# A change to a kernel

A Trainium2 kernel in Tile for eight cores. Each change is traced through the code before it is run; then its result is given, and at the end why.

## The inputs

From the reference program:

~~~python
kernel_name = 'mk_conv_seq_d2_conv_nchw256_b52492'
def setup_float32(seed: int = 0):
    np.random.seed(seed)
    _w = jnp.asarray
    def _rec_inputs():
        import jax
        import jax.numpy as jnp
        _gk = jax.random.key(0)
        x = -0.0005207 + 1.001 * jax.random.normal(jax.random.fold_in(_gk, 1), (2, 256, 64, 64), jnp.float32)
        return x
    x = _rec_inputs()
    def _L0_conv_setup():
        import jax, jax.numpy as jnp
        import numpy as np
        C = 256
        NUM_HEADS = 4
        REDUCTION = 4
        RED = C // REDUCTION
        HEAD_DIM = RED // NUM_HEADS
        SCALE = HEAD_DIM ** (-0.5)
        LN_EPS = 1e-05
        key = jax.random.key(0)
        ks = jax.random.split(key, 9)
        B, H, W = (2, 64, 64)
        x = jax.random.normal(ks[0], (B, C, H, W), dtype=jnp.float32)
        norm_w = jnp.ones((C,), jnp.float32)
        norm_b = jnp.zeros((C,), jnp.float32)
        qkv_w = jax.random.normal(ks[1], (3 * RED, C), jnp.float32) * C ** (-0.5)
        out_w = jax.random.normal(ks[2], (C, RED), jnp.float32) * RED ** (-0.5)
        conv1_w = jax.random.normal(ks[3], (C // 2, C), jnp.float32) * C ** (-0.5)
        conv1_b = jax.random.normal(ks[4], (C // 2,), jnp.float32) * 0.01
        conv2_w = jax.random.normal(ks[5], (1, C // 2), jnp.float32) * (C // 2) ** (-0.5)
        conv2_b = jax.random.normal(ks[6], (1,), jnp.float32) * 0.01
        gamma = jnp.ones((1,), jnp.float32) * 0.5
        return {'x': x, 'norm_w': norm_w, 'norm_b': norm_b, 'qkv_w': qkv_w, 'out_w': out_w, 'conv1_w': conv1_w, 'conv1_b': conv1_b, 'conv2_w': conv2_w, 'conv2_b': conv2_b, 'gamma': gamma}
    _L0_conv_all = _L0_conv_setup()
    _L0_conv_in = {k: v for k, v in _L0_conv_all.items() if k in ('norm_w', 'norm_b', 'qkv_w', 'out_w', 'conv1_w', 'conv1_b', 'conv2_w', 'conv2_b', 'gamma', )}
    del _L0_conv_all
    def _L1_conv_setup():
        import jax, jax.numpy as jnp
        import numpy as np
        HEADS = 4
        key = jax.random.key(0)
        ks = jax.random.split(key, 5)
        return {'x': jax.random.normal(ks[0], (2, 256, 64, 64), dtype=jnp.float32), 'w_qkv': jax.random.normal(ks[1], (768, 256), dtype=jnp.float32) * 0.02, 'b_qkv': jax.random.normal(ks[2], (768,), dtype=jnp.float32) * 0.02, 'w_out': jax.random.normal(ks[3], (256, 256), dtype=jnp.float32) * 0.02, 'b_out': jax.random.normal(ks[4], (256,), dtype=jnp.float32) * 0.02}
    _L1_conv_all = _L1_conv_setup()
    _L1_conv_in = {k: v for k, v in _L1_conv_all.items() if k in ('w_qkv', 'b_qkv', 'w_out', 'b_out', )}
    del _L1_conv_all
    return {
        "x": x,
        "L0_conv_norm_w": _L0_conv_in["norm_w"],
        "L0_conv_norm_b": _L0_conv_in["norm_b"],
        "L0_conv_qkv_w": _L0_conv_in["qkv_w"],
        "L0_conv_out_w": _L0_conv_in["out_w"],
        "L0_conv_conv1_w": _L0_conv_in["conv1_w"],
        "L0_conv_conv1_b": _L0_conv_in["conv1_b"],
        "L0_conv_conv2_w": _L0_conv_in["conv2_w"],
        "L0_conv_conv2_b": _L0_conv_in["conv2_b"],
        "L0_conv_gamma": _L0_conv_in["gamma"],
        "L1_conv_w_qkv": _L1_conv_in["w_qkv"],
        "L1_conv_b_qkv": _L1_conv_in["b_qkv"],
        "L1_conv_w_out": _L1_conv_in["w_out"],
        "L1_conv_b_out": _L1_conv_in["b_out"],
    }
def setup_inputs():
    return {k: jnp.asarray(v).astype(jnp.bfloat16) for k, v in setup_float32(0).items()}
~~~

## The kernel

This version passes the check below. Parts that the changes do not touch are left out, as marked.

~~~python
from concourse import bass, mybir
from concourse.dve_ops import TENSOR_TENSOR_REDUCE
from concourse.masks import make_identity
from concourse.kernels.custom_comms.mesh import tile_mesh_allgather_device
BF = mybir.dt.bfloat16
I32 = mybir.dt.int32
F32 = mybir.dt.float32
ACT = mybir.ActivationFunctionType
ALU = mybir.AluOpType
AX = mybir.AxisListType
GROUPS = [list(range(8))]
K0_NORM2 = 100.0 / 16
Q0_MAX = 7.2
QK1_MAX = 3.0
class InOrder:
    def __init__(self, tc, engine):
        self._tc, self._engine = tc, engine
    def __getattr__(self, name):
        f = getattr(self._engine, name)
        def call(*a, **k):
            return self._tc.keep_in_program_order(f(*a, **k))
        return call
def input_shard_spec():
    return {}
def kernel(tc, ins, outs):
# ... lines 26 to 29 left out
    outr = out.rearrange("b (j p) h w -> b p j (h w)", p=128)
    with tc.sbuf_pool(name="const", bufs=1) as cp:
# ... lines 32 to 35 left out
      ):
# ... lines 37 to 39 left out
        def misc(shape, dt, name):
            return pp.tile(shape, dt, name=name, tag="misc", bufs=2)
        xall = dp.tile([128, 8, 2, 512], BF, name="xall")
        xown = dp.tile([128, 2, 512], BF, name="xown")
        def xch(b, j):
            return xall[:, j, :, :] if b == 0 else xown[:]
        def load_chunk(b, j):
            off = ((pid + j) % 8) * 512 if j else pid * 512
            nc.sync.dma_start(out=xch(b, j), in_=xr[b, :, :, bass.ds(off, 512)])
        wq0 = dp.tile([96, 2, 256], BF, name="wq0")
        nc.scalar.dma_start(out=wq0[:], in_=ins["L0_conv_qkv_w"].rearrange("(t p) c -> p t c", p=96))
        nwb = dp.tile([96, 256], BF, name="nwb")
        nc.scalar.dma_start(out=nwb[:], in_=ins["L0_conv_norm_w"][:].partition_broadcast(96))
        nbb = dp.tile([96, 256], BF, name="nbb")
# ... lines 54 to 57 left out
        ident = cp.tile([128, 128], BF, name="ident")
        make_identity(nc, ident[:])
        onec = cp.tile([128, 1], BF, name="onec")
        dve.memset(onec[:], 1.0)
        mhalf = cp.tile([128, 4], F32, name="mhalf")
        nc.gpsimd.memset(mhalf[:], -0.5)
        zero = dp.tile([128, 512], BF, name="zero")
        dve.memset(zero[:], 0.0)
        def keep_clock(n):
            pw = pp.tile([128, 2, 512], F32, name="s", tag="s", bufs=2)
            for i in range(n):
                pe.matmul(pw[:, i % 2, :], zero[:, 0:128], zero[:], start=True, stop=True)
        keep_clock(9)
        gam = cp.tile([128, 1], BF, name="gam")
        ow0 = dp.tile([128, 2, 64], BF, name="ow0")
        c1 = dp.tile([128, 256], BF, name="c1")
        b1 = cp.tile([128, 1], BF, name="b1")
        w2 = cp.tile([128, 1], BF, name="w2")
        b2 = cp.tile([128, 1], BF, name="b2")
        wqk = dp.tile([128, 3, 2, 256], BF, name="wqk")
        bq1 = cp.tile([128, 3, 2], BF, name="bq1")
        wo = dp.tile([128, 2, 4, 2, 64], BF, name="wo")
        bo = cp.tile([128, 2], BF, name="bo")
        def late_loads():
            ld = nc.sync.dma_start
            ld(out=gam[:], in_=ins["L0_conv_gamma"][:].partition_broadcast(128))
            ld(out=ow0[:], in_=ins["L0_conv_out_w"].rearrange("(t p) r -> p t r", p=128))
# ... lines 85 to 94 left out
            for dup in range(2):
                for t in range(2):
                    ld(out=wo[:, t, :, dup, :], in_=ins["L1_conv_w_out"][128 * t:128 * t + 128, :].rearrange("p (h r) -> p h r", h=4))
            ld(out=bo[:], in_=ins["L1_conv_b_out"].rearrange("(t p) -> p t", p=128))
        w1 = dp.tile([96, 2, 256], F32, name="w1")
        wm = cp.tile([96, 2], F32, name="wm")
        wc = dp.tile([96, 2, 256], BF, name="wc")
        wT = cp.tile([128, 2, 193], BF, name="wT")
        dve.memset(wT[:, :, 128:129], 1.0 / 256)
        kT0 = dp.tile([128, 8, 512], BF, name="kT0")
        v00 = dp.tile([128, 32, 4, 17], BF, name="v00")
        pay0 = dp.tile([128, 784], BF, name="kv1")
        gat0 = dp.tile([128, 8, 784], BF, name="kv1g")
        qT = [dp.tile([128, 3, 512], BF, name=f"qT{b}") for b in range(2)]
        stg = [dp.tile([128, 4, 4, 32], BF, name=f"stg{i}") for i in range(3)]
        qb = [dp.tile([128, 512], BF, name=f"qb{b}") for b in range(2)]
        n2 = dp.tile([128, 36, 4], F32, name="n2")
        lim = dp.tile([128, 7], F32, name="lim")
        met = dp.tile([128, 7], F32, name="met")
        padm = dp.tile([96, 4, 32], BF, name="padm")
        hm4 = dp.tile([128, 4], F32, name="hm4")
        hm = cp.tile([128, 3], F32, name="hm")
        def kdst(b, j):
            return kT0[:, j, :] if b == 0 else pay0[:, 0:512]
        def vdst(b, j):
            return v00[:, 4 * j:4 * j + 4, :, :] if b == 0 else pay0[:, 512:784].rearrange("p (k h d) -> p k h d", k=4, h=4)
        def k_l0(b, mt):
            i, k = divmod(mt, 4)
            return kT0[:, i, 128 * k:128 * k + 128] if b == 0 else gat0[:, i, 128 * k:128 * k + 128]
        def v_l0(b, mt, h):
            i, k = divmod(mt, 4)
            return v00[:, mt, h, :] if b == 0 else gat0[:, i, 512 + 68 * k + 17 * h:512 + 68 * k + 17 * h + 17]
        for i in range(3):
            dve.memset(stg[i][:], 0.0)
        dve.memset(padm[:], 0.0)
        dve.memset(v00[:, :, :, 16:17], 0.25)
        dve.memset(vdst(1, 0)[:, :, :, 16:17], 0.25)
        dve.tensor_reduce(hm4[:], ident[:].rearrange("p (h d) -> p h d", h=4), axis=AX.X, op=ALU.add)
        dve.tensor_copy(hm[:, 1:3], hm4[:].rearrange("p (a e) -> p e a", a=2)[:, 1, :])
        dve.tensor_add(hm[:, 0:1], hm4[:, 0:1], hm4[:, 2:3])
        qlo = cp.tile([128, 3], F32, name="qlo")
        qhi = cp.tile([128, 3], F32, name="qhi")
        dve.tensor_scalar_mul(qlo[:], hm[:], -Q0_MAX)
        dve.tensor_scalar_mul(qhi[:], hm[:], Q0_MAX)
        for t in range(2):
            dve.custom_op(TENSOR_TENSOR_REDUCE, out=w1[:, t, :], in0=wq0[:, t, :], in1=nwb[:], s0=0.0, s1=1.0, accum_out=wm[:, t:t + 1])
        dve.tensor_scalar_mul(wm[:], wm[:], 1.0 / 256)
        for t in range(2):
            dve.tensor_scalar(wc[:, t, :], w1[:, t, :], wm[:, t:t + 1], None, op0=ALU.subtract)
        xsq00 = wp.tile([128, 2, 512], BF, name="xsq", bufs=2)
        act.activation(xsq00[:], xch(0, 0), ACT.Square)
        pt = misc([128, 2, 192], BF, "pt")
        for ct in range(2):
            for t in range(2):
                pe.transpose(pt[:, ct, 96 * t:96 * t + 96], wc[:, t, 128 * ct:128 * ct + 128], ident[:96, :96])
        bcol = dp.tile([96, 2], F32, name="bcol")
        bcolb = dp.tile([96, 2], BF, name="bcolb")
        bqc = cp.tile([128, 1], F32, name="bqc")
        brow = cp.tile([128, 64], F32, name="brow")
        def bias(t):
            dve.custom_op(TENSOR_TENSOR_REDUCE, out=w1[:, t, :], in0=wq0[:, t, :], in1=nbb[:], s0=0.0, s1=1.0, accum_out=bcol[:, t:t + 1])
            dve.tensor_copy(bcolb[:, t:t + 1], bcol[:, t:t + 1])
        bias(0)
        dve.tensor_copy(padm[0:64, :, 0:16], ident[0:64, 0:64].rearrange("p (h d) -> p h d", h=4))
        dve.tensor_copy(wT[:, :, 0:128], pt[:, :, 64:192])
        dve.tensor_copy(wT[:, :, 129:193], pt[:, :, 0:64])
        def bias_q():
            pb = pp.tile([128, 1], F32, name="pbq", tag="acc", bufs=2)
            pe.matmul(pb[:], padm[:].rearrange("p h e -> p (h e)"), bcolb[:, 0:1], start=True, stop=True)
            dve.tensor_copy(bqc[:], pb[:])
        def bias_v():
            bb = dp.tile([96, 128], BF, name="bb")
            dve.tensor_copy(bb[:], bcol[:, 1:2].to_broadcast([96, 128]))
            pb = misc([128, 96], F32, "pb")
            pe.matmul(pb[:], bb[:], ident[:96, :96], start=True, stop=True)
            dve.tensor_copy(brow[:], pb[:, 32:96])
        def squares(xc):
            xsq = wp.tile([128, 2, 512], BF, name="xsq", bufs=2)
            dve.tensor_mul(xsq[:], xc, xc)
            return xsq
        def project(dst, xc, blks, cols):
            for i, blk in enumerate(blks):
                for ct in range(2):
                    pe.matmul(dst[:, i, :], xc[:, ct, 128 * blk:128 * blk + 128], wT[:, ct, cols], start=(ct == 0), stop=(ct == 1))
        def stats(xc, xsq):
            pst = misc([128, 4, 2], F32, "pst")
            for i, src in enumerate((xc, xsq)):
                for blk in range(4):
                    for ct in range(2):
                        pe.matmul(pst[:, blk, i:i + 1], src[:, ct, 128 * blk:128 * blk + 128], wT[:, ct, 128:129], start=(ct == 0), stop=(ct == 1))
            sx = wp.tile([128, 4], F32, name="sx")
            dve.tensor_copy(sx[:], pst[:, :, 0])
            msq = wp.tile([128, 4], F32, name="msq")
            dve.scalar_tensor_tensor(msq[:], sx[:], 16.0, sx[:], op0=ALU.mult, op1=ALU.mult)
            var = wp.tile([128, 4], F32, name="var")
            dve.scalar_tensor_tensor(var[:], pst[:, :, 1], 16.0, msq[:], op0=ALU.mult, op1=ALU.subtract)
            dve.tensor_scalar(var[:], var[:], 0.0, 16e-5, op0=ALU.max, op1=ALU.add)
            rst = wp.tile([128, 4], F32, name="rst", bufs=3)
            nc.gpsimd.tensor_tensor(rst[:], var[:], mhalf[:], op=ALU.pow)
            r2 = wp.tile([128, 4], F32, name="r2", bufs=3)
            nc.gpsimd.tensor_mul(r2[:], rst[:], rst[:])
            return rst, r2
        def scaled(dst, src, rst, lo=0, n=4):
            dve.tensor_mul(dst, src.rearrange("p k (h d) -> p k h d", h=4),
                           rst[:, lo:lo + n].unsqueeze(2).unsqueeze(3).to_broadcast([128, n, 4, 16]))
        def key_norms(pkv, n):
            kc = wp.tile([128, n, 64], BF, name=f"kc{n}", bufs=1)
            dve.tensor_copy(kc[:], pkv[:, :, 0:64])
            sq = wp.tile([128, n, 64], BF, name=f"ksq{n}", bufs=1)
            dve.tensor_mul(sq[:], kc[:], kc[:])
            nraw = wp.tile([128, n, 4], F32, name=f"nraw{n}")
            dve.tensor_reduce(nraw[:], sq[:].rearrange("p k (h d) -> p k h d", h=4), axis=AX.X, op=ALU.add)
            return nraw
        def key_scales(nraw, rst, r2, dst, lo=0, n=4):
            dve.tensor_mul(dst, nraw[:], r2[:, lo:lo + n].unsqueeze(2).to_broadcast([128, n, 4]))
            fk = wp.tile([128, n, 4], F32, name=f"fk{n}")
            dve.scalar_tensor_tensor(fk[:], dst, K0_NORM2, rst[:, lo:lo + n].unsqueeze(2).to_broadcast([128, n, 4]), op0=ALU.is_le, op1=ALU.mult)
            return fk
        def staged_keys(dst, pkv, fk, n=4):
            dve.tensor_mul(dst, pkv[:, :, 0:64].rearrange("p k (h d) -> p k h d", h=4), fk[:].unsqueeze(3).to_broadcast([128, n, 4, 16]))
        def turned(i, tag="misc"):
            pt = pp.tile([128, 512], BF, name="ptk", tag=tag, bufs=2)
            for blk in range(4):
                pe.transpose(pt[:, 128 * blk:128 * blk + 128], stg[i][:, blk, :, :].rearrange("p h d -> p (h d)"), ident[:])
            return pt
        def biased(b, pt):
            dve.tensor_scalar(qb[b][:], pt[:], 4.0, bqc[:, 0:1], op0=ALU.mult, op1=ALU.add)
        def masked(b, e):
            dve.tensor_scalar(qT[b][:, e, :], qb[b][:], qhi[:, e:e + 1], qlo[:, e:e + 1], op0=ALU.min, op1=ALU.max)
        KV = slice(0, 128)
        QC = slice(129, 193)
        def first_chunk():
            xc = xch(0, 0)
            rst, r2 = stats(xc, xsq00)
            pq = pp.tile([128, 4, 64], F32, name="pq0", tag="acc", bufs=2)
            project(pq, xc, range(4), QC)
            pkv = misc([128, 4, 128], F32, "pkv")
            project(pkv, xc, range(4), KV)
            bias_q()
            xsq01 = wp.tile([128, 2, 512], BF, name="xsq", bufs=2)
            act.activation(xsq01[:], xch(0, 1), ACT.Square)
            nraw = key_norms(pkv, 4)
            pend1 = stats(xch(0, 1), xsq01)
            keep_clock(5)
            scaled(stg[0][:, :, :, 0:16], pq[:], rst)
            ptq = turned(0, "acc")
            fk = key_scales(nraw, rst, r2, n2[:, 0:4, :])
            staged_keys(stg[1][:, :, :, 0:16], pkv, fk)
            biased(0, ptq)
            keep_clock(3)
            ptk = turned(1)
            act.copy(kdst(0, 0), ptk[:])
            masked(0, 0)
            masked(0, 1)
            masked(0, 2)
            scaled(vdst(0, 0)[:, :, :, 0:16], pkv[:, :, 64:128], rst)
            return pend1
        def chunk_gen(j, done=None):
            xc = xch(0, j)
            xsq = None if done else squares(xc)
            pkv = misc([128, 4, 128], F32, "pkv")
            project(pkv[:, 0:2, :], xc, (0, 1), KV)
            yield
            project(pkv[:, 2:4, :], xc, (2, 3), KV)
            nraw = key_norms(pkv, 4)
            yield
            rst, r2 = done or stats(xc, xsq)
            yield
            fk = key_scales(nraw, rst, r2, n2[:, 4 * j:4 * j + 4, :])
            staged_keys(stg[1][:, :, :, 0:16], pkv, fk)
            scaled(vdst(0, j)[:, :, :, 0:16], pkv[:, :, 64:128], rst)
            yield
            ptk = turned(1)
            dve.tensor_copy(kdst(0, j), ptk[:])
        def own1_gen():
            xc = xch(1, 0)
            xsq = squares(xc)
            yield
            rst, r2 = stats(xc, xsq)
            yield
            pq = misc([128, 4, 64], F32, "pq0")
            project(pq, xc, range(4), QC)
            scaled(stg[0][:, :, :, 0:16], pq[:], rst)
            yield
            for half in range(2):
                pkv = misc([128, 2, 128], F32, "pkv")
                project(pkv, xc, (2 * half, 2 * half + 1), KV)
                fk = key_scales(key_norms(pkv, 2), rst, r2, n2[:, 32 + 2 * half:34 + 2 * half, :], 2 * half, 2)
                staged_keys(stg[2][:, 2 * half:2 * half + 2, :, 0:16], pkv, fk, 2)
                scaled(vdst(1, 0)[:, 2 * half:2 * half + 2, :, 0:16], pkv[:, :, 64:128], rst, 2 * half, 2)
                yield
            ptk = turned(2)
            dve.tensor_copy(kdst(1, 0), ptk[:])
            yield
            share0()
            yield
            ptq = turned(0)
            biased(1, ptq)
            yield
            for e in range(3):
                masked(1, e)
            yield
        def share0():
            with tc.collective(replica_groups=GROUPS, shared_outs=[gat0[:]], sems=1) as cc:
                (recv,) = cc.sems
                n = cc.remote_dma_broadcast_einops(gat0[:], pay0[:], remote_sem=recv, repeat="R p f -> S p R f")
                cc.wait_inc(recv, n, acquire=[gat0[:]])
        flag = cp.tile([1, 1], I32, name="flag")
        o0 = {}
        acc0 = {}
        def s_l0(b, mt, hp):
            s = pp.tile([128, 2, 512], F32, name="s", tag="s", bufs=2)
            if hp == 0:
                pe.matmul(s[:, 0, 0:192], zero[:, 0:128], zero[:, 0:192], start=True, stop=True)
            for e in range(2):
                r = slice(0, 128) if hp else slice(64 * e, 64 * e + 64)
                pe.matmul(s[:, e, :], k_l0(b, mt)[r, :], qT[b][r, 1 + e if hp else 0, :], start=True, stop=True)
            return s
        def exp_(s, scale):
            p = wp.tile([128, 2, 512], BF, name="p", tag="p", bufs=4)
            act.activation(p[:], s[:], ACT.Exp, scale=scale)
            return p
        def av_l0(b, mt, hp, p):
            if mt == 0 and hp == 0:
                acc0[b] = pp.tile([128, 4, 4, 17], F32, name="acc0", tag="acc", bufs=2)
# ... lines 320 to 325 left out
            if mt == 31 and hp == 1:
                rs = wp.tile([128, 4, 4], F32, name="rs0")
                dve.reciprocal(rs[:], acc[:, :, :, 16])
                on = wp.tile([128, 4, 4, 16], F32, name="on0")
                dve.tensor_mul(on[:], acc[:, :, :, 0:16], rs[:].unsqueeze(3).to_broadcast([128, 4, 4, 16]))
                o0[b] = on
        owT = cp.tile([64, 2, 128], BF, name="owT")
        c1T = cp.tile([128, 2, 128], BF, name="c1T")
        wqT = cp.tile([128, 3, 2, 2, 128], BF, name="wqT")
        woT = cp.tile([128, 4, 2, 128], BF, name="woT")
        bvrow = cp.tile([128, 256], F32, name="bvrow")
        def turn_weights(*jobs):
            for dst, srcs in jobs:
                pt = misc([128, 2, 128], BF, "ptw")
                for k, src in enumerate(srcs):
                    pe.transpose(pt[:, k, :], src, ident[:])
                dve.tensor_copy(dst, pt[:])
                yield
        def weights0():
            dve.tensor_scalar_mul(ow0[:], ow0[:], gam[:, 0:1])
            yield
            pt = misc([64, 2, 128], BF, "pto")
            for t in range(2):
                pe.transpose(pt[:, t, :], ow0[:, t, :], ident[:])
            dve.tensor_copy(owT[:], pt[:])
            yield
            bias(1)
            yield from turn_weights((c1T[:], [c1[:, 128 * t:128 * t + 128] for t in range(2)]))
            bias_v()
        def weights1():
            wf = wqT[:].rearrange("p s q t o -> p (s q t) o")
            yield from turn_weights(*((wf[:, 2 * sq:2 * sq + 2, :], [wqk[:, sq // 2, sq % 2, 128 * t:128 * t + 128] for t in range(2)])
                                      for sq in range(6)))
            bvb = dp.tile([128, 2, 128], BF, name="bvb")
            dve.tensor_copy(bvb[:], bq1[:, 2, :].unsqueeze(2).to_broadcast([128, 2, 128]))
            yield
            pbv = misc([128, 256], F32, "pbv")
            for q in range(2):
                pe.matmul(pbv[:, 128 * q:128 * q + 128], bvb[:, q, :], ident[:], start=True, stop=True)
            dve.tensor_copy(bvrow[:], pbv[:])
        def weights2():
            wof = woT[:].rearrange("p h t c -> p (h t) c")
            yield from turn_weights(*((wof[:, 2 * h:2 * h + 2, :], [wo[:, t, h, :, :].rearrange("p e r -> p (e r)") for t in range(2)])
                                      for h in range(4)))
        dyn = {}
        def dyn_gen(b):
            pd = misc([128, 512], F32, "pd")
            for ct in range(2):
                pe.matmul(pd[:], c1T[:, ct, :], xch(b, 0)[:, ct, :], start=(ct == 0), stop=(ct == 1))
            d1 = wp.tile([128, 512], BF, name="d1", bufs=1)
            dve.tensor_scalar(d1[:], pd[:], b1[:, 0:1], 0.0, op0=ALU.add, op1=ALU.max)
            yield
            pdy = misc([128, 4], F32, "pdy")
            for blk in range(4):
                pe.matmul(pdy[:, blk:blk + 1], d1[:, 128 * blk:128 * blk + 128], w2[:], start=True, stop=True)
            dy = wp.tile([128, 4], F32, name="dy")
            dve.tensor_scalar(dy[:], pdy[:], b2[:, 0:1], None, op0=ALU.add)
            dyn[b] = dy
        x1 = [dp.tile([128, 2, 512], BF, name=f"x1{b}") for b in range(2)]
        q1 = [dp.tile([128, 2, 512], BF, name=f"q1{b}") for b in range(2)]
        pay = [dp.tile([128, 2064], BF, name=f"pay{b}") for b in range(2)]
        qs = [dp.tile([128, 8, 2, 8, 8], BF, name=f"qs{b}") for b in range(2)]
        qr = [dp.tile([128, 8, 2, 8, 8], BF, name=f"qr{b}") for b in range(2)]
        gat = [dp.tile([128, 8, 2064], BF, name=f"gat{b}") for b in range(2)]
        def l1_init(b):
            nc.gpsimd.memset(pay[b][:, 1024:2064].rearrange("p (k h d) -> p k h d", k=4, h=4)[:, :, :, 64:65], 1.0)
        def l0_out(b):
            ob = wp.tile([128, 4, 64], BF, name="ob")
            on = o0[b][:].rearrange("p k h d -> p k (h d)")
            dve.tensor_add(on, on, brow[:].unsqueeze(1).to_broadcast([128, 4, 64]))
            dve.tensor_mul(ob[:], on, dyn[b][:].unsqueeze(2).to_broadcast([128, 4, 64]))
            yield
            pt = misc([64, 512], BF, "pto0")
            for blk in range(4):
                pe.transpose(pt[:, 128 * blk:128 * blk + 128], ob[:, blk, :], ident[:])
            oT = wp.tile([64, 512], BF, name="oT0")
            dve.tensor_copy(oT[:], pt[:])
            yield
            for t in range(2):
                px = misc([128, 512], F32, "px")
                pe.matmul(px[:], owT[:, t, :], oT[:], start=True, stop=False)
                pe.matmul(px[:], ident[:], xch(b, 0)[:, t, :], start=False, stop=True)
                yield
                th = wp.tile([128, 512], F32, name="th", bufs=1)
                act.activation(th[:], px[:], ACT.Tanh, scale=0.5)
                dve.tensor_scalar(x1[b][:, t, :], th[:], 0.5, 0.5, op0=ALU.mult, op1=ALU.add)
                yield
        def l1_proj(b):
            for q in range(2):
                pk = misc([128, 512], F32, "pk")
                for ct in range(2):
                    pe.matmul(pk[:], wqT[:, 1, q, ct, :], x1[b][:, ct, :], start=(ct == 0), stop=(ct == 1))
                    if ct == 0:
                        yield
                dve.tensor_scalar(pay[b][:, 512 * q:512 * q + 512], pk[:], QK1_MAX, -QK1_MAX, op0=ALU.min, op1=ALU.max)
                yield
            wv = wqT[:, 2]
            pv4 = pay[b][:, 1024:2064].rearrange("p (k h d) -> p k h d", k=4, h=4)
            for k2 in range(2):
                pv = misc([128, 2, 256], F32, "pv")
                for kk in range(2):
                    blk = 2 * k2 + kk
                    for ct in range(2):
                        pe.matmul(pv[:, kk, :].rearrange("p (q o) -> p q o", q=2), x1[b][:, ct, 128 * blk:128 * blk + 128],
                                         wv[:, :, ct, :], start=(ct == 0), stop=(ct == 1))
                dve.tensor_add(pv4[:, 2 * k2:2 * k2 + 2, :, 0:64], pv[:].rearrange("p k (h d) -> p k h d", h=4),
                                     bvrow[:].rearrange("p (h d) -> p h d", h=4).unsqueeze(1).to_broadcast([128, 2, 4, 64]))
                yield
            for q in range(2):
                pq = misc([128, 512], F32, "pq")
                for ct in range(2):
                    pe.matmul(pq[:], wqT[:, 0, q, ct, :], x1[b][:, ct, :], start=(ct == 0), stop=(ct == 1))
                    if ct == 0:
                        yield
                dve.tensor_scalar(qs[b][:, :, q, :, :].rearrange("p S i o -> p o S i"),
                                        pq[:].rearrange("p (o S i) -> p o S i", o=8, S=8), bq1[:, 0, q:q + 1], QK1_MAX, op0=ALU.add, op1=ALU.min)
                dve.tensor_scalar(qs[b][:, :, q, :, :], qs[b][:, :, q, :, :], -QK1_MAX, None, op0=ALU.max)
                yield
            with tc.collective(replica_groups=GROUPS, shared_outs=[gat[b][:], qr[b][:]], sems=1) as cc:
                (recv,) = cc.sems
                i1 = cc.remote_dma_broadcast_einops(gat[b][:], pay[b][:], remote_sem=recv, repeat="R p f -> S p R f")
                i2 = cc.remote_dma_broadcast_einops(qr[b][:].rearrange("p R q i o -> p R (q i o)"), qs[b][:].rearrange("p S q i o -> p S (q i o)"),
                                                    remote_sem=recv, rearrange="R p S f -> S p R f")
                cc.wait_inc(recv, i1 + i2, acquire=[gat[b][:], qr[b][:]])
        def l1_recv(b):
            for q in range(2):
                dve.tensor_copy(q1[b][:, q, :].rearrange("p (i R o) -> p i R o", i=8, R=8),
                                      qr[b][:, :, q, :, :].rearrange("p R i o -> p i R o"))
        acc1 = {}
        ob1 = {}
        def s_l1(b, nb, m2):
            s = pp.tile([128, 2, 2, 2, 128], F32, name="s", tag="s", bufs=2)
            for q in range(2):
                for m in range(2):
                    r, blk = divmod(2 * m2 + m, 4)
                    for e in range(2):
                        w = slice(64 * e, 64 * e + 64)
                        pe.matmul(s[:, e, q, m, :], gat[b][w, r, 512 * q + 128 * blk:512 * q + 128 * blk + 128],
                                  q1[b][w, q, 128 * nb:128 * nb + 128], start=True, stop=True)
            return s
        def av_l1(b, nb, m2, p):
            if m2 == 0:
                acc1[b, nb] = pp.tile([128, 4, 65], F32, name="acc1", tag="acc", bufs=2)
            acc = acc1[b, nb]
            for m in range(2):
                r, blk = divmod(2 * m2 + m, 4)
# ... lines 472 to 477 left out
                                  start=(m2 == 0 and m == 0 and h == 0), stop=(m2 == 15 and m == 1), skip_group_check=True)
            if m2 == 15:
                rs = wp.tile([128, 4], F32, name="rs1")
                dve.reciprocal(rs[:], acc[:, :, 64])
                ob1[b, nb] = wp.tile([128, 4, 64], BF, name="ob1", bufs=2)
                dve.tensor_mul(ob1[b, nb][:], acc[:, :, 0:64], rs[:].unsqueeze(2).to_broadcast([128, 4, 64]))
        def l1_out(b, nb):
            ob = ob1[b, nb]
            last = (b, nb) == (1, 1)
            W = 257 if last else 256
            y = wp.tile([128, W], BF, name="ylast" if last else "y", bufs=1 if last else 2)
            yv = y[:, 0:256].rearrange("p (t n) -> p t n", t=2)
            for e in range(2):
                w = slice(64 * e, 64 * e + 64)
                py = misc([128, 2, 64], F32, "py")
                for t in range(2):
                    for h in range(4):
                        pe.matmul(py[:, t, :], woT[w, h, t, :], ob[w, h, :], start=(h == 0), stop=(h == 3))
                if last and e == 0:
                    bad = wp.tile([128, 7], F32, name="bad", bufs=1)
                    dve.tensor_tensor(bad[:], met[:], lim[:], op=ALU.is_ge)
                    dve.tensor_reduce(y[:, 256:257], bad[:], axis=AX.X, op=ALU.max)
                for t in range(2):
                    dve.scalar_tensor_tensor(yv[:, t, w], py[:, t, :], bo[:, t:t + 1], x1[b][:, t, 128 * nb + 64 * e:128 * nb + 64 * e + 64],
                                             op0=ALU.add, op1=ALU.add)
                yield
            yg = wp.tile([128, 8, W], BF, name="yglast" if last else "yg", bufs=1 if last else 2)
            tile_mesh_allgather_device(tc, yg[:], y[:], "R p f -> S p R f", replica_groups=GROUPS)
            for t in range(2):
                nc.sync.dma_start(out=outr[b, :, t, :].rearrange("p (r n) -> p r n", r=8)[:, :, 128 * nb:128 * nb + 128],
                                  in_=yg[:, :, 128 * t:128 * t + 128])
            if last:
                yield
                pf = misc([1, 8], F32, "pf")
                pe.matmul(pf[:], onec[:], yg[:, :, 256:257].rearrange("p r o -> p (r o)"), start=True, stop=True)
                nbad = wp.tile([1, 1], F32, name="nbad")
                dve.tensor_reduce(nbad[:], pf[:], axis=AX.X, op=ALU.add)
                dve.tensor_copy(flag[:], nbad[:])
        def checks(cols):
            for c in cols:
                src = {0: n2[:].rearrange("p k h -> p (k h)"), 1: qb[0][:], 2: qb[1][:], 3: pay[0][:, 0:1024], 4: pay[1][:, 0:1024],
                       5: qs[0][:].rearrange("p S q i o -> p (S q i o)"), 6: qs[1][:].rearrange("p S q i o -> p (S q i o)")}[c]
                dve.tensor_reduce(met[:, c:c + 1], src, axis=AX.X, op=ALU.max, apply_absolute_value=True)
                dve.memset(lim[:, c:c + 1], K0_NORM2 if c == 0 else Q0_MAX if c < 3 else QK1_MAX)
                yield
        groups = []
        for b in range(2):
            for mt in range(32):
                for hp in range(2):
                    groups.append((lambda b=b, mt=mt, hp=hp: s_l0(b, mt, hp), lambda p, b=b, mt=mt, hp=hp: av_l0(b, mt, hp, p), 1.0))
        for b in range(2):
            for nb in range(4):
                for m2 in range(16):
                    groups.append((lambda b=b, nb=nb, m2=m2: s_l1(b, nb, m2), lambda p, b=b, nb=nb, m2=m2: av_l1(b, nb, m2, p), 0.125))
        fill = {}
        def at(g, f):
            fill.setdefault(g, []).append(f)
        def spread(g, gen, steps=(1,)):
            def piece(g, i):
                def f():
                    if next(gen, at) is not at:
                        n = g + steps[min(i, len(steps) - 1)]
                        fill.setdefault(n, []).append(piece(n, i + 1))
                return f
            at(g, piece(g, 0))
        def chain(*gens):
            for gen in gens:
                yield from gen
                yield
        at(0, late_loads)
        pend1 = first_chunk()
        chunk1 = chunk_gen(1, pend1)
        spread(0, chunk1, (1, 2, 1))
        for j in range(2, 8):
            spread(8 * j - 14, chunk_gen(j), (2, 2, 3, 2))
        spread(6, own1_gen(), (2, 8, 8, 8, 5, 1, 10, 1))
        spread(21, chain(weights0(), dyn_gen(0)), (2, 6, 2, 14, 2, 6))
        spread(63, weights1(), (1,))
        spread(105, weights2(), (3,))
        spread(84, chain(dyn_gen(1)))
        for b in range(2):
            at(60 + 64 * b, lambda b=b: l1_init(b))
            spread(70 + 64 * b, chain(l0_out(b), l1_proj(b)), (2,))
        spread(115, checks((0, 1, 2, 3, 5)), (4,))
        spread(200, checks((4, 6)), (4,))
        at(118, lambda: l1_recv(0))
        at(184, lambda: l1_recv(1))
        for b in range(2):
            for nb in range(4):
                if (b, nb) != (1, 3):
                    spread(129 + 64 * b + 16 * (nb + 1), (lambda b, nb: (yield from l1_out(b, nb)))(b, nb), (1, 1, 20) if (b, nb) == (1, 1) else (1,))
        N = len(groups)
        ss = {g: groups[g][0]() for g in range(2)}
        next(chunk1)
        for g in range(N):
            p = exp_(ss.pop(g), groups[g][2])
# ... lines 574 to 581 left out
      with tc.If(unsafe > 0):
# ... lines 583 to 586 left out
        ):
            pe, dve, act = nc.tensor, nc.vector, nc.scalar
            stg = [dp.tile([128, 4, 4, 32], BF, name=f"stgs{i}") for i in range(2)]
            for i in range(2):
                dve.memset(stg[i][:], 0.0)
            for b in range(2):
                xs = dp.tile([128, 2, 4096], BF, name="xs")
                nc.sync.dma_start(out=xs[:], in_=xr[b])
                x1s = dp.tile([128, 2, 4096], BF, name="x1s")
                qa = dp.tile([128, 3, 4096], BF, name="qa")
                ka = dp.tile([128, 4096], BF, name="ka")
                va = dp.tile([128, 32, 4, 17], BF, name="va")
                dya = dp.tile([128, 32], F32, name="dya")
                dve.memset(va[:, :, :, 16:17], 0.25)
                qT[b] = qa
                def attend(acc, h, scores, scale, values):
                    S = wp.tile([128, 4096], F32, name="S", bufs=1)
                    for i in range(8):
                        ps = pp.tile([128, 512], F32, name="fs", tag="fs", bufs=2)
                        scores(ps, i)
                        dve.tensor_copy(S[:, 512 * i:512 * i + 512], ps[:])
                    mx = wp.tile([128, 1], F32, name="mx")
                    dve.tensor_reduce(mx[:], S[:], axis=AX.X, op=ALU.max)
                    dve.tensor_scalar_mul(mx[:], mx[:], -scale)
                    P = wp.tile([128, 4096], BF, name="P", bufs=1)
                    act.activation(P[:], S[:], ACT.Exp, scale=scale, bias=mx[:, 0:1])
                    for i in range(8):
                        pt = pp.tile([128, 4, 128], BF, name="ft", tag="ft", bufs=2)
                        for k in range(4):
                            m = 4 * i + k
                            pe.transpose(pt[:, k, :], P[:, 128 * m:128 * m + 128], ident[:])
                        PT = wp.tile([128, 4, 128], BF, name="PT")
                        dve.tensor_copy(PT[:], pt[:])
# ... lines 620 to 622 left out
                for j in range(8):
                    xc = xs[:, :, 512 * j:512 * j + 512]
                    rst, _ = stats(xc, squares(xc))
                    pq = misc([128, 4, 64], F32, "pq0")
                    project(pq, xc, range(4), QC)
                    scaled(stg[0][:, :, :, 0:16], pq[:], rst)
                    ptq = turned(0)
                    qf = wp.tile([128, 512], F32, name="qf")
                    dve.tensor_scalar(qf[:], ptq[:], 4.0, bqc[:, 0:1], op0=ALU.mult, op1=ALU.add)
                    for e in range(3):
                        dve.tensor_scalar_mul(qa[:, e, 512 * j:512 * j + 512], qf[:], hm[:, e:e + 1])
                    pkv = misc([128, 4, 128], F32, "pkv")
                    project(pkv, xc, range(4), KV)
                    scaled(stg[1][:, :, :, 0:16], pkv[:, :, 0:64], rst)
                    scaled(va[:, 4 * j:4 * j + 4, :, 0:16], pkv[:, :, 64:128], rst)
                    ptk = turned(1)
                    dve.tensor_copy(ka[:, 512 * j:512 * j + 512], ptk[:])
                    pd = misc([128, 512], F32, "pd")
                    for ct in range(2):
                        pe.matmul(pd[:], c1T[:, ct, :], xc[:, ct, :], start=(ct == 0), stop=(ct == 1))
                    d1 = wp.tile([128, 512], BF, name="d1", bufs=1)
# ... lines 644 to 648 left out
                with tc.For_i(0, 32, 1) as i:
                    qt = wp.tile([128, 3, 128], BF, name="qt")
                    dve.tensor_copy(qt[:], qa[:, :, bass.ds(i * 128, 128)])
                    xt = wp.tile([128, 2, 128], BF, name="xt")
                    dve.tensor_copy(xt[:], xs[:, :, bass.ds(i * 128, 128)])
                    dy = wp.tile([128, 1], F32, name="dy1")
                    dve.tensor_copy(dy[:], dya[:, bass.ds(i, 1)])
                    acc = pp.tile([128, 4, 17], F32, name="accs", tag="acc", bufs=1)
                    for h in range(4):
                        w, e = {0: (slice(0, 64), 0), 2: (slice(64, 128), 0), 1: (slice(0, 128), 1), 3: (slice(0, 128), 2)}[h]
                        def scores(ps, m):
                            pe.matmul(ps[:], qt[w, e, :], ka[w, 512 * m:512 * m + 512], start=True, stop=True)
                        attend(acc, h, scores, 1.0, lambda m, h: va[:, m, h, :])
                    rs = wp.tile([128, 4], F32, name="rss")
                    dve.reciprocal(rs[:], acc[:, :, 16])
                    on = wp.tile([128, 4, 16], F32, name="ons")
# ... lines 665 to 667 left out
                    ob = wp.tile([128, 64], BF, name="obs")
# ... lines 669 to 671 left out
                    oT = wp.tile([64, 128], BF, name="oTs")
# ... lines 673 to 677 left out
                    th = wp.tile([128, 2, 128], F32, name="ths")
                    act.activation(th[:], px[:], ACT.Tanh, scale=0.5)
                    dve.tensor_scalar(x1s[:, :, bass.ds(i * 128, 128)], th[:], 0.5, 0.5, op0=ALU.mult, op1=ALU.add)
                q1s = dp.tile([128, 2, 4096], BF, name="q1s")
                k1s = dp.tile([128, 2, 4096], BF, name="k1s")
                v1s = dp.tile([128, 32, 4, 65], BF, name="v1s")
# ... lines 684 to 705 left out
                with tc.For_i(0, 32, 1) as i:
                    qt = wp.tile([128, 2, 128], BF, name="qt1")
                    dve.tensor_copy(qt[:], q1s[:, :, bass.ds(i * 128, 128)])
                    xt = wp.tile([128, 2, 128], BF, name="xt1")
                    dve.tensor_copy(xt[:], x1s[:, :, bass.ds(i * 128, 128)])
                    acc = pp.tile([128, 4, 65], F32, name="accs1", tag="acc", bufs=1)
                    for h in range(4):
                        q, w = h // 2, slice(64 * (h % 2), 64 * (h % 2) + 64)
                        def scores(ps, m):
                            pe.matmul(ps[:], qt[w, q, :], k1s[w, q, 512 * m:512 * m + 512], start=True, stop=True)
                        attend(acc, h, scores, 0.125, lambda m, h: v1s[:, m, h, :])
                    rs = wp.tile([128, 4], F32, name="rss1")
                    dve.reciprocal(rs[:], acc[:, :, 64])
                    ob = wp.tile([128, 4, 64], BF, name="obs1")
                    dve.tensor_mul(ob[:], acc[:, :, 0:64], rs[:].unsqueeze(2).to_broadcast([128, 4, 64]))
                    y = wp.tile([128, 2, 128], BF, name="ys")
# ... lines 722 to 731 left out
~~~

## The check

Each version is built for the chip and then run in the instruction-level simulator with its race detector on. The run must end, and the outputs must be finite and agree with the reference within bounds. A version can fail by a data race, a semaphore race, a deadlock, NaN or inf, wrong values, a read of memory that it has not written, or a refusal by the build. The simulator fills memory that was never written with NaN and refuses most reads of bytes that still belong to an earlier tile. Tile gives a tile its slot at its first write; tiles of one tag take their slots in the order in which the code first writes them, while other ready work may be reordered; a deadlock over slots is found when the kernel is built.

## Change 1, to the kernel above

~~~diff
--- before.py
+++ after.py
@@ -142,7 +142,8 @@
         for t in range(2):
             dve.tensor_scalar(wc[:, t, :], w1[:, t, :], wm[:, t:t + 1], None, op0=ALU.subtract)
         xsq00 = wp.tile([128, 2, 512], BF, name="xsq", bufs=2)
-        act.activation(xsq00[:], xch(0, 0), ACT.Square)
+        act.activation(xsq00[:, 0, :], xch(0, 0)[:, 0, :], ACT.Square)
+        dve.tensor_mul(xsq00[:, 1, :], xch(0, 0)[:, 1, :], xch(0, 0)[:, 1, :])
         pt = misc([128, 2, 192], BF, "pt")
         for ct in range(2):
             for t in range(2):
@@ -154,11 +155,11 @@
         def bias(t):
             dve.custom_op(TENSOR_TENSOR_REDUCE, out=w1[:, t, :], in0=wq0[:, t, :], in1=nbb[:], s0=0.0, s1=1.0, accum_out=bcol[:, t:t + 1])
             dve.tensor_copy(bcolb[:, t:t + 1], bcol[:, t:t + 1])
-        bias(0)
-        dve.tensor_copy(padm[0:64, :, 0:16], ident[0:64, 0:64].rearrange("p (h d) -> p h d", h=4))
         dve.tensor_copy(wT[:, :, 0:128], pt[:, :, 64:192])
         dve.tensor_copy(wT[:, :, 129:193], pt[:, :, 0:64])
         def bias_q():
+            bias(0)
+            dve.tensor_copy(padm[0:64, :, 0:16], ident[0:64, 0:64].rearrange("p (h d) -> p h d", h=4))
             pb = pp.tile([128, 1], F32, name="pbq", tag="acc", bufs=2)
             pe.matmul(pb[:], padm[:].rearrange("p h e -> p (h e)"), bcolb[:, 0:1], start=True, stop=True)
             dve.tensor_copy(bqc[:], pb[:])
@@ -205,8 +206,10 @@
             nraw = wp.tile([128, n, 4], F32, name=f"nraw{n}")
             dve.tensor_reduce(nraw[:], sq[:].rearrange("p k (h d) -> p k h d", h=4), axis=AX.X, op=ALU.add)
             return nraw
-        def key_scales(nraw, rst, r2, dst, lo=0, n=4):
+        def key_scales(nraw, rst, r2, dst, lo=0, n=4, between=None):
             dve.tensor_mul(dst, nraw[:], r2[:, lo:lo + n].unsqueeze(2).to_broadcast([128, n, 4]))
+            if between:
+                between()
             fk = wp.tile([128, n, 4], F32, name=f"fk{n}")
             dve.scalar_tensor_tensor(fk[:], dst, K0_NORM2, rst[:, lo:lo + n].unsqueeze(2).to_broadcast([128, n, 4]), op0=ALU.is_le, op1=ALU.mult)
             return fk
@@ -234,24 +237,25 @@
             xsq01 = wp.tile([128, 2, 512], BF, name="xsq", bufs=2)
             act.activation(xsq01[:], xch(0, 1), ACT.Square)
             nraw = key_norms(pkv, 4)
-            pend1 = stats(xch(0, 1), xsq01)
-            keep_clock(5)
-            scaled(stg[0][:, :, :, 0:16], pq[:], rst)
+            keep_clock(7)
+            fk = key_scales(nraw, rst, r2, n2[:, 0:4, :], between=lambda: scaled(stg[0][:, :, :, 0:16], pq[:], rst))
             ptq = turned(0, "acc")
-            fk = key_scales(nraw, rst, r2, n2[:, 0:4, :])
             staged_keys(stg[1][:, :, :, 0:16], pkv, fk)
             biased(0, ptq)
-            keep_clock(3)
+            keep_clock(1)
             ptk = turned(1)
             act.copy(kdst(0, 0), ptk[:])
             masked(0, 0)
             masked(0, 1)
             masked(0, 2)
             scaled(vdst(0, 0)[:, :, :, 0:16], pkv[:, :, 64:128], rst)
-            return pend1
+            return xsq01
         def chunk_gen(j, done=None):
             xc = xch(0, j)
-            xsq = None if done else squares(xc)
+            if done:
+                done = done()
+            else:
+                xsq = squares(xc)
             pkv = misc([128, 4, 128], F32, "pkv")
             project(pkv[:, 0:2, :], xc, (0, 1), KV)
             yield
@@ -372,6 +376,8 @@
             pd = misc([128, 512], F32, "pd")
             for ct in range(2):
                 pe.matmul(pd[:], c1T[:, ct, :], xch(b, 0)[:, ct, :], start=(ct == 0), stop=(ct == 1))
+                if ct == 0:
+                    yield
             d1 = wp.tile([128, 512], BF, name="d1", bufs=1)
             dve.tensor_scalar(d1[:], pd[:], b1[:, 0:1], 0.0, op0=ALU.add, op1=ALU.max)
             yield
@@ -404,6 +410,7 @@
             for t in range(2):
                 px = misc([128, 512], F32, "px")
                 pe.matmul(px[:], owT[:, t, :], oT[:], start=True, stop=False)
+                yield
                 pe.matmul(px[:], ident[:], xch(b, 0)[:, t, :], start=False, stop=True)
                 yield
                 th = wp.tile([128, 512], F32, name="th", bufs=1)
@@ -425,6 +432,8 @@
                 pv = misc([128, 2, 256], F32, "pv")
                 for kk in range(2):
                     blk = 2 * k2 + kk
+                    if kk:
+                        yield
                     for ct in range(2):
                         pe.matmul(pv[:, kk, :].rearrange("p (q o) -> p q o", q=2), x1[b][:, ct, 128 * blk:128 * blk + 128],
                                          wv[:, :, ct, :], start=(ct == 0), stop=(ct == 1))
@@ -481,12 +490,18 @@
                 dve.reciprocal(rs[:], acc[:, :, 64])
                 ob1[b, nb] = wp.tile([128, 4, 64], BF, name="ob1", bufs=2)
                 dve.tensor_mul(ob1[b, nb][:], acc[:, :, 0:64], rs[:].unsqueeze(2).to_broadcast([128, 4, 64]))
+        residual = {}
+        def l1_residual(b, nb):
+            residual[b, nb] = xb = wp.tile([128, 2, 128], F32, name="xb", bufs=2)
+            for t in range(2):
+                dve.tensor_scalar(xb[:, t, :], x1[b][:, t, 128 * nb:128 * nb + 128], bo[:, t:t + 1], None, op0=ALU.add)
         def l1_out(b, nb):
             ob = ob1[b, nb]
             last = (b, nb) == (1, 1)
             W = 257 if last else 256
             y = wp.tile([128, W], BF, name="ylast" if last else "y", bufs=1 if last else 2)
             yv = y[:, 0:256].rearrange("p (t n) -> p t n", t=2)
+            xb = residual.pop((b, nb))
             for e in range(2):
                 w = slice(64 * e, 64 * e + 64)
                 py = misc([128, 2, 64], F32, "py")
@@ -497,14 +512,12 @@
                     bad = wp.tile([128, 7], F32, name="bad", bufs=1)
                     dve.tensor_tensor(bad[:], met[:], lim[:], op=ALU.is_ge)
                     dve.tensor_reduce(y[:, 256:257], bad[:], axis=AX.X, op=ALU.max)
-                for t in range(2):
-                    dve.scalar_tensor_tensor(yv[:, t, w], py[:, t, :], bo[:, t:t + 1], x1[b][:, t, 128 * nb + 64 * e:128 * nb + 64 * e + 64],
-                                             op0=ALU.add, op1=ALU.add)
+                dve.tensor_add(yv[:, :, w], py[:], xb[:, :, w])
                 yield
             yg = wp.tile([128, 8, W], BF, name="yglast" if last else "yg", bufs=1 if last else 2)
             tile_mesh_allgather_device(tc, yg[:], y[:], "R p f -> S p R f", replica_groups=GROUPS)
             for t in range(2):
-                nc.sync.dma_start(out=outr[b, :, t, :].rearrange("p (r n) -> p r n", r=8)[:, :, 128 * nb:128 * nb + 128],
+                (nc.scalar if (b, nb, t) == (1, 3, 1) else nc.sync).dma_start(out=outr[b, :, t, :].rearrange("p (r n) -> p r n", r=8)[:, :, 128 * nb:128 * nb + 128],
                                   in_=yg[:, :, 128 * t:128 * t + 128])
             if last:
                 yield
@@ -545,8 +558,8 @@
                 yield from gen
                 yield
         at(0, late_loads)
-        pend1 = first_chunk()
-        chunk1 = chunk_gen(1, pend1)
+        xsq01 = first_chunk()
+        chunk1 = chunk_gen(1, lambda: stats(xch(0, 1), xsq01))
         spread(0, chunk1, (1, 2, 1))
         for j in range(2, 8):
             spread(8 * j - 14, chunk_gen(j), (2, 2, 3, 2))
@@ -557,13 +570,14 @@
         spread(84, chain(dyn_gen(1)))
         for b in range(2):
             at(60 + 64 * b, lambda b=b: l1_init(b))
-            spread(70 + 64 * b, chain(l0_out(b), l1_proj(b)), (2,))
+            spread(66 + 64 * b, chain(l0_out(b), l1_proj(b)), (2,))
         spread(115, checks((0, 1, 2, 3, 5)), (4,))
         spread(200, checks((4, 6)), (4,))
-        at(118, lambda: l1_recv(0))
-        at(184, lambda: l1_recv(1))
+        at(121, lambda: l1_recv(0))
+        at(186, lambda: l1_recv(1))
         for b in range(2):
             for nb in range(4):
+                at(118 + 64 * b + 16 * (nb + 1), lambda b=b, nb=nb: l1_residual(b, nb))
                 if (b, nb) != (1, 3):
                     spread(129 + 64 * b + 16 * (nb + 1), (lambda b, nb: (yield from l1_out(b, nb)))(b, nb), (1, 1, 20) if (b, nb) == (1, 1) else (1,))
         N = len(groups)
~~~

### Trace

1. Hunks in order.
 - `xsq00` is filled half by `act` and half by `dve`.
 - `bias(0)` and the `padm` copy move into `bias_q` (`w1`, `bcol`, `bcolb`, `padm`).
 - `key_scales` gains `between`.
 - `first_chunk`: `stats(xch(0, 1), xsq01)` leaves, `scaled(stg[0])` moves into `between`, `keep_clock` counts become 7 and 1, and `xsq01` is returned.
 - `chunk_gen` calls `done()` first (tag `misc`).
 - `dyn_gen` yields between the two `pd` matmuls (tag `misc`).
 - `l0_out` yields between the two `px` matmuls (tag `misc`).
 - `l1_proj` yields between the `pv` halves (tag `misc`).
 - `l1_residual` is new: `xb` [128, 2, 128] F32, bufs=2.
 - `l1_out` adds `xb` instead of `bo` and `x1`; one output DMA goes to `nc.scalar`.
 - The driver: a lambda for chunk 1, the `l0_out` chain starts at 66 + 64b, `l1_recv` at 121 and 186, and residuals at 118 + 64b + 16(nb+1).

2. `xsq00`. Both halves are written before `stats(xc, xsq00)` reads them, from `xch(0, 0)`, loaded by DMA. The operands are BF16 in SBUF, starting on the same partition. Tile derives the dependencies of both halves. Closed.

3. `bias(0)` inside `bias_q`. It overwrites `w1[:, 0, :]`. Are its earlier readers finished? `dve.tensor_scalar(wc[:, t, :], w1[:, t, :], ...)` precedes it in the code, so the write follows as a tracked write-after-read. The `pb` matmul reads `padm` and `bcolb[:, 0:1]`, both now written above it in `bias_q`. `bqc` is first read in `biased(0, ptq)`, later. `bias(1)` stays in `weights0`.

4. Tag `acc` in `first_chunk`. `pq` and `pbq` take the two slots, and `turned(0, "acc")` is the third tile. `pbq` is freed by the copy to `bqc`; `pq` is freed by `scaled(stg[0]...)`, which now runs inside `key_scales`, still ahead of `turned`. `ptq` also reads `stg[0]`, written there. No cycle. `keep_clock(7)` and `keep_clock(1)` write `s` tiles that nobody reads.

5. Chunk 1. `done = done()` returns the tuple `(rst, r2)`; later `done or stats(xc, xsq)` short-circuits, so the unset `xsq` is never evaluated. `xsq01` is the second of two `xsq` slots, and its reader is issued by `next(chunk1)`, before chunk 2 at g=2. For `misc`, `pst` of chunk 1 comes before its `pkv`, and chunk 0's `pkv` already had its last read, `scaled(vdst(0, 0)...)`, in the code. Sound.

6. The `dyn_gen` yield. `misc` has `bufs=2`. Which tiles are held when `pd` stays open? The pieces of `chain(weights0(), dyn_gen(0))`, from 21 with steps (2, 6, 2, 14, 2, 6), fall as follows:
 - 21: scales `ow0`.
 - 23: `pto`.
 - 29: `bias(1)` and `ptw`.
 - 31: `bias_v`, then the chain's own yield.
 - 45: `pd` allocated, matmul ct=0, new yield.
 - 47: matmul ct=1, then `d1` reads `pd`.
 - 53: `pdy`.
 So `pd` holds a slot from 45 to 47. Before the change it was opened and read within piece 45.

7. Chunk generators. For j, the start is 8j - 14 with steps (2, 2, 3, 2).
 - First in the loop, j=2: 2, 4, 6, 9, 11.
 - A middle one, j=4: 18, 20, 22, 25, 27.
 - Last, j=7: 42, 44, 46, 49, 51.
 For j=7, `pkv` is first written at 42 and last read at 49 by `staged_keys` and `scaled(vdst(0, j)...)`. At 46 the piece is `rst, r2 = done or stats(xc, xsq)`, and `stats` opens `pst = misc([128, 4, 2], F32, "pst")`.

8. At g=46 three `misc` tiles therefore meet: `pkv` of chunk 7 (42 to 49), `pd` (45 to 47) and the new `pst`, for two slots. Can either held slot free before `pst` is written?
 - `pkv` is freed after `key_scales(nraw, rst, r2, ...)`, `staged_keys` and `scaled`. These need `rst`, which comes from `pst`. No.
 - `pd` is freed after `dve.tensor_scalar(d1[:], pd[:], ...)`, which needs the ct=1 matmul issued at 47, behind the `pst` matmuls of 46 on `pe`.

9. May the ct=1 matmul be moved ahead of `pst`? The class `InOrder` wraps every call in `self._tc.keep_in_program_order(...)`, and the fallback explicitly rebinds `pe, dve, act = nc.tensor, nc.vector, nc.scalar`. The binding used by the main part lies in left-out lines, but this rebinding shows that the main `pe` is something else, the wrapper. `keep_in_program_order` keeps the matmuls on `pe` in code order, so once `pst` leads the queue, ct=1 cannot pass it. Hence `pst` waits for a slot, `pd` waits for a matmul behind `pst`, and `pkv` waits for `pst`. The cycle is closed.

10. Does another piece soften this? `own1_gen` falls at 6, 8, 16, 24, 32, 37, 38, 48, 49, 50, 51, so nothing from it runs at 45 to 47. The left-out loop runs `fill`, whose keys are fixed by `spread`; 45, 46 and 47 are separate trips, in that order. The step list of `dyn_gen(0)` was not altered, so the two-trip gap stands.

11. Other new holds. The chain for b=0 from 66: `px` is held at 70 to 72 and 76 to 78. `weights1` (63 to 70) opens and closes its tiles within pieces. `dyn_gen(1)` holds `pd` at 84 and 85 while `pk` is opened at 84 and closed at 86; that is two tiles, and `pdy` at 86 comes after `pd` was read. `pv` is held at 92 to 94 and 96 to 98, alone. These fit two slots.

12. Remaining parts. `xb` is written at 134 for (0,0) and popped at 145; for (1,1) 214 and 225; for (1,3) 246, inside N=256. `tensor_add` takes one PSUM input, `py`, which is legal. The b=0 chain reaches its collective at 108, before `l1_recv(0)` at 121; for b=1 it is 172 and 186. No fault here.

13. Weighing. The slot cycle at g=46 is fixed by the printed schedule and does not depend on timing. Its unseen supports are the binding of `pe` and the left-out loop that runs `fill`. No other fault was found. The forecast is that the build finds a deadlock over the `misc` slots.

Verdict before the run: it deadlocks (chance of passing: 5 in 100).

### Result

The version deadlocked.

~~~text
concourse.bass_interp.DeadlockException: Deadlock detected!
Tile pst_1438 (needed by I-1439, InstMatmult from kernel.py::21) is waiting for a slot of tag 'misc' of pool 'ps' (bufs=2); all of that tag's slots are held by pd_1422, pkv_1361.
If the tiles on a line above must be live at the same time, raise bufs= for their tag or give some of them another tag.
Core 0, ins I-1440, InstMatmult from kernel.py::21 deadlocked waiting for instruction I-1439, InstMatmult from kernel.py::21 to start in instruction I-1440
Core 0, ins I-1441, InstMatmult from kernel.py::21 deadlocked waiting for instruction I-1440, InstMatmult from kernel.py::21 to start in instruction I-1441
Core 0, ins I-1445, InstMatmult from kernel.py::21 deadlocked waiting for instruction I-1444, InstMatmult from concourse/kernels/
~~~

## Trying a fix

Step 8 of the trace found this fault: pst_1438 is chunk 7's `pst` at 46, pkv_1361 its `pkv` and pd_1422 the `pd` of `dyn_gen(0)`, filling both `misc` slots (bufs=2). The repair must close `pd` before trip 46.

~~~diff
--- before.py
+++ after.py
@@ -565,5 +565,5 @@
             spread(8 * j - 14, chunk_gen(j), (2, 2, 3, 2))
         spread(6, own1_gen(), (2, 8, 8, 8, 5, 1, 10, 1))
-        spread(21, chain(weights0(), dyn_gen(0)), (2, 6, 2, 14, 2, 6))
+        spread(21, chain(weights0(), dyn_gen(0)), (2, 6, 2, 13, 1, 8))
         spread(63, weights1(), (1,))
         spread(105, weights2(), (3,))
~~~

The `pd` matmuls now fall at 44 and 45, and `d1` reads `pd` at 45, so at 46 only `pkv` of chunk 7 is held and `pst` finds a slot. Chunk 6 opens and copies its `ptk` at 43, before `pd` opens. `pdy` stays at 53, before `l0_out(0)` at 66. Longer holds of `px`, 70 to 74 and 76 to 80, meet at most one other tile. The remaining risk is a second fault in unseen lines. Chance of passing: 88 in 100.

The patched version passed the check.

The run confirms that the build now finds slots for every tile and that the outputs agree; on a chip the patched version was not run. The patch cures the fault by moving `pd`. It keeps the new `yield`, but its two matmuls are now one trip apart instead of two. Dropping that `yield` would also mend it, at the cost of that part of the change. The longer `px` holds were not tested alone. That the repair must close `pd` before trip 46 was too strict: opening `pd` only after chunk 7's `pkv` has been read for the last time, at 49, would also break the cycle by the same count.

## Why change 1 failed

Two rules decide. Tag `misc` has `bufs=2`, by the definition of `misc` in the code, and the matmuls on `pe` are kept in code order by `InOrder`, as `kernel.py::21` in the message shows. Before the change `pd` was opened and read within one piece, at 45, so it was never held into the trip that opens `pst`.

On a chip. The build stops while the instructions are being ordered, so no program exists and nothing reaches a chip.

The trace in hindsight. The forecast before the run was right, and steps 6 to 8 decided it.

Step 11 is false in "`px` is held at 70 to 72 and 76 to 78". The Tanh that reads `px` comes one piece after the second matmul, so `px` is held from 70 to 74 and from 76 to 80. Its finding that these spans fit two slots still holds, and the patched version passed with them.

Step 9 rested partly on left-out lines, the binding of `pe` in the main part. The message's matmuls come from `kernel.py::21`, the `keep_in_program_order` line of `InOrder`, and, after the one that waits for the slot, each one shown waits for the one before to start, which settles that doubt.

To carry over. When a `yield` is added between the first write and the last read of a tile, recompute from the step list which trips the tile now spans, and count it and the other tiles of its tag that are open on those trips against `bufs`, including one that a held tile needs in order to be freed. The same count is due when only the step list changes. If the count exceeds `bufs`, it is a deadlock when no held tile can be freed without work that waits behind the new tile's first write; otherwise the new tile only waits for its slot.
